# A change to a kernel

A Trainium2 kernel in raw Bass. Each change is traced through the code before it is run; then its result is given, and at the end why.

## The inputs

From the reference program:

~~~python
kernel_name = 'mk_flamingo_gated_d1_seqx_r4_893e5c'
~~~

The reference program's inputs, by name, type and shape:

~~~text
x: float32 [4, 512, 512]
itok_BxS_13_99985: int32 [4, 512]
ctx_2048: float32 [4, 512, 512]
g_xattn: float32 [1]
g_ffn: float32 [1]
L0_ffn_gate_W: float32 [6, 512]
L0_ffn_W1: float32 [6, 512, 352]
L0_ffn_b1: float32 [6, 352]
L0_ffn_W2: float32 [6, 352, 512]
L0_ffn_b2: float32 [6, 512]
~~~

## The kernel

This version passes the check below. Parts that the changes do not touch are left out, as marked.

~~~python
from contextlib import ExitStack
import math
import concourse.bass as bass
from concourse import mybir
FP32 = mybir.dt.float32
FP32R = mybir.dt.float32r
BF16 = mybir.dt.bfloat16
FP16 = mybir.dt.float16
I32 = mybir.dt.int32
U32 = mybir.dt.uint32
U16 = mybir.dt.uint16
ALU = mybir.AluOpType
ACT = mybir.ActivationFunctionType
AX_X = mybir.AxisListType.X
P = 128
EPS = 1e-5
VOCAB = 25000
def at_least(engine, sem, value):
    if not (isinstance(value, int) and value <= 0):
        engine.wait_ge(sem, value)
def wait_apart(engine, sem, value, counted):
    engine.wait_ge(sem, value)
    if not isinstance(value, int):
        engine.sem_inc(counted, 1)
class Chain:
    def __init__(self, engine, sem, counted):
        self.engine, self.sem, self.counted, self.at = engine, sem, counted, 0
    def sign(self, ins):
        self.at = self.at + 1
        ins.then_inc(self.sem, 1)
        return self.at
    def wait(self, count, apart=False):
        if apart:
            wait_apart(self.engine, self.sem, count, self.counted)
        else:
            self.engine.wait_ge(self.sem, count)
    def run(self, ins, apart=False):
        self.wait(self.sign(ins), apart)
def flamingo_kernel(nc, x, ids, ctx, g_xattn, g_ffn, gate_w, w1, b1, w2, b2, out):
    B, S, D = x.shape
    E = ctx.shape[0]
    F1 = ctx.shape[1]
    NE, _, F2 = w1.shape
    N = B * S
    KD = D // P
    DS = D + 2
    KF1 = F1 // P
    IDC = N // P
    FIRST_BY_POOL = 3
    FAR = 1024.0
    AFTER_ROWS = E - 1
    WARM = (30, 10, 9)
    TILES = N // P + E - 1
    RING = 8
    AHEAD = 4
    TT = S // P
    EARLY = TT + E - 1
    PREP = TILES - 7
    PAIRED = range(E + 1, TILES)
    LATER = TILES - E
    TURNED = E + 3
    BY_ACT = (0, 1)
    BY_DVE = tuple(n for n in range(E * KD) if n not in BY_ACT)
    FC = -(-F2 // P)
    MA = F2 - (FC - 1) * P
    MB = P - MA
    LW = F2 - MB - (FC - 1) * P
    TABLES = KD + 2 * FC + 1
    ORDER = (tuple(range(FC)), (0, FC - 1, 1))
    REST = (FC - 1) * P
    W1N = KD * P + KD * REST
    WN = W1N + FC * D
    PARTS = [slice(0, KD * P), slice(KD * P, W1N), slice(W1N, WN)]
    EXPERT_IDS = VOCAB // E
# ... lines 75 to 77 left out
    x1_rows = nc.dram_tensor("x1_scratch", [N + TILES * P, DS], FP32, kind="Internal").ap()
    with ExitStack() as stack:
        def sb(name, shape, dt=FP32):
            return stack.enter_context(nc.sbuf_tensor(name, shape, dt))
        def sem(name):
            return stack.enter_context(nc.semaphore(name))
        banks = [stack.enter_context(nc.psum_tensor(f"bank{i}", [P, 512], FP32)) for i in range(8)]
        hT_ps, aT_ps, y_ps, z_ps = banks[0:4]
        t_ps, hid_ps, o_ps = banks[0:2], (z_ps, y_ps), banks[4:8]
# ... lines 87 to 100 left out
        act_last = sb("act_last", [P, S])
        X1B = TT * DS
        CTX = E * KD * F1 * 4
        FIRST = [TT * D * 4, 2 * S * 4, KD * S * 4, KD * S * 4, X1B * 4]
        region = (nc.sbuf_base + 31) // 32 * 32
        sb("region", [P, (2 * CTX + sum(FIRST)) // 4])
        def at(name, shape, dt, offset):
            return nc.alloc_sbuf_tensor_at(name, shape, dt, offset=region + offset)
# ... lines 109 to 124 left out
        def turned(j):
            return TURNED <= j < TILES
        def hT_of(j):
            return (hT1_hi, hT1_lo) if j == 1 or (turned(j) and j % 2) else (hT_hi, hT_lo)
        def hT_bank(j):
            return aT_ps if j == 1 else hT_ps
        def z_bank(j):
            return y_ps if j == 0 else z_ps
# ... lines 133 to 137 left out
        def x1_of(b, start, size):
            return (x1_even, x1_odd, x1_third)[b % 3][:, start:start + size]
        def by_dma(b):
            return 1 < b < B
        def mix_bank(b):
            return t_ps[1] if b else o_ps[0]
        def rest_of(tensor, start, stop):
            return tensor[:, PARTS[1]].rearrange("p (k f) -> p k f", k=KD)[:, :, start:stop]
        def part_of(tensor, piece, s=0):
            if piece == 1:
                return rest_of(tensor, 0, P + LW if s else REST)
            if piece == 0:
                return tensor[:, PARTS[0]].rearrange("p (k f) -> p k f", k=KD)
            return tensor[:, PARTS[2]]
        def h2T_of(b, k):
            place = slice((b % 2) * (KD * S) + k * S, (b % 2) * (KD * S) + (k + 1) * S)
            if b == 0:
                place = slice(k * S, (k + 1) * S)
                return h2T_hi0[:, place], h2T_lo0[:, place]
            return ctx_hi[:, place], ctx_lo[:, place]
# ... lines 158 to 169 left out
        def ring_place(r, start, size):
            return x_eighth[:, start:start + size] if r == RING - 1 else x_ring[:, r * DS + start:r * DS + start + size]
        used = [IDC * 2 * TILES // 2]
        def table(*shape):
            start = used[0]
            used[0] = start + math.prod(shape)
            assert used[0] <= WN - D
            flat = w_raw[0][:, start:used[0]]
            if len(shape) == 1:
                return flat
            return flat.rearrange("p (a b) -> p a b", b=shape[1])
# ... lines 181 to 214 left out
        DIGITS = 2
        tile_hot = w_raw[0][:, 0:IDC * DIGITS * LATER // 2].bitcast(FP16).rearrange("p (c g j) -> p c g j", g=DIGITS, j=LATER)
        slot_hot = w_raw[1][:, 0:IDC * P // 2].bitcast(FP16).rearrange("p (c s) -> p c s", s=P)
        FIRST_AT = IDC * P // 2
# ... lines 219 to 289 left out
        hid_done, gelu_done, a2_ready = sem("hid_done"), sem("gelu_done"), sem("a2_ready")
        pair_done, o_done, o_taken, out_stored = sem("pair_done"), sem("o_done"), sem("o_taken"), sem("out_stored")
        pads_made, waited = sem("pads_made"), sem("waited")
        b1_padded, masks_made = sem("b1_padded"), sem("masks_made")
        half_copied, folded = sem("half_copied"), sem("folded")
# ... lines 295 to 303 left out
        def b1_of(s, c, rows, e):
            place = (KD + s * FC + c) * NE
            return tables[rows, place:place + NE][:, bass.ds(e, 1)]
        def halves_of(b, t):
            if b == B - 1 and t == TT - 1:
                return [slice(0, D // 2), slice(D // 2, D)]
            return [slice(0, D)]
        def store_rows(engine, b, t, cols, taken):
            engine.wait_ge(o_taken, taken + 1)
            engine.dma_start(out.rearrange("b s d -> (b s) d")[b * S + t * P:b * S + (t + 1) * P, cols],
                             x1_of(b, t * DS + cols.start, cols.stop - cols.start)).then_inc(out_stored, 16)
        primed = (o_taken, out_stored, gelu_done, a2_ready)
        def wait_primed(engine, sem, value):
            engine.wait_ge(sem, value + 1)
        def wait_pair(engine, b, s):
            if s == 0:
                engine.wait_ge(pair_done, b + 1)
            else:
                engine.wait_ge(o_done, TT * (b + 1))
        @block.sync
        def _(sp):
# ... lines 325 to 331 left out
            def load_x1(b):
                for t in range(TT):
                    sp.dma_start(x1_of(b, t * DS, DS),
                                 x1_rows[bass.ds(b * S + t * P, P), :]).then_inc(x1_here[t], 16)
            def load_experts(b):
# ... lines 337 to 341 left out
                def w1_cols(e, start, stop):
                    return w1[bass.ds(e, 1), :, start:stop].rearrange("o (k p) f -> p (o k) f", p=P)
                def w2_rows(e, start, stop):
                    return w2[bass.ds(e, 1), start:stop].rearrange("o f d -> (o f) d")
                def w2_blocks(e, start):
                    return w2[bass.ds(e, 1), start:start + full].rearrange("o (c p) d -> p (o c) d", p=P)
# ... lines 348 to 359 left out
                sp.dma_start(part_of(second, 0), w1_cols(two, MB, MB + P)).then_inc(w1_here[1], 16)
                sp.dma_start(rest_of(second, 0, P + LW), w1_cols(two, MB + P, F2)).then_inc(w1_rest_here[1], 16)
                for e, rows in ((one, (64, 65, 96)), (two, (66, 67, 97))):
                    for row in rows:
                        sp.dma_start(b2_rows[row:row + 1, :], b2[bass.ds(e, 1), :]).then_inc(w2_here[1], 16)
                sp.dma_start(blocks[1], w2_blocks(two, MB)).then_inc(w2_here[1], 16)
                for half in range(2):
                    sp.dma_start(second[half * LW:(half + 1) * LW, last], w2_rows(two, F2 - LW, F2)).then_inc(w2_here[1], 16)
            def store(b):
                for t in range(TT):
                    store_rows(sp, b, t, halves_of(b, t)[0], TT * b + t + 1)
            def turn_row_words(js):
                for j in js:
                    sp.wait_ge(row_words_made, j - TURNED + 1)
                    sp.dma_start_transpose(row_words_T[:, j % 2], row_words[:, j % 2].rearrange("p g d -> p (g d)")).then_inc(
                        row_words_turned[j % 2], 16)
# ... lines 376 to 383 left out
            def turn_words(b):
                for t in range(TT):
                    sp.wait_ge(words_made, TT * (b - 2) + t + 1)
                    if t == 0:
                        at_least(sp, first_joined, 2 * (b - 2))
                    sp.dma_start_transpose(words_T[:, t], words[:, t].rearrange("p g d -> p (g d)")).then_inc(words_turned[t], 16)
# ... lines 390 to 407 left out
        def _(pool):
# ... lines 409 to 434 left out
            pool.wait_ge(masks_made, 6)
            pool.tensor_tensor(bias_mask[:, 0:2], bias_mask[:, 0:2], bias_mix[:, 0:2], ALU.add).then_inc(masks_made, 1)
            pool.wait_ge(pslot_done, 1)
            for c in range(FIRST_BY_POOL):
# ... lines 439 to 444 left out
            def gather(j, r):
                pool.indirect_dma_start(ring_place(r, 0, D), None, x_rows,
                                        bass.IndirectOffsetOnAxis(get_rows[:, j:j + 1], 0)).then_inc(gathered[r], 16)
            def inverse_root(j):
                pool.wait_ge(ve_ready, j + 1)
                pool.tensor_tensor(rstd1[:, :], ve1[:, :], half[:, 0:1],
                                   ALU.pow).then_inc(rstd_ready, 1)
            def scatter(j, r):
                pool.wait_ge(x1_ready, j + 1)
                deviation = ring_place(r, DS - 1, 1)
                chain.run(pool.tensor_tensor(deviation, deviation, half[:, 0:1], ALU.pow), apart=True)
                pool.indirect_dma_start(x1_rows, bass.IndirectOffsetOnAxis(put_rows[:, j:j + 1], 0),
                                        ring_place(r, 0, DS), None).then_inc(scattered[r], 16)
            def landed(j):
                pool.wait_ge(scattered[j % RING], 16 * (j // RING) + 16)
                pool.sem_inc(tiles_landed, 1)
# ... lines 461 to 466 left out
            def by_expert(values):
                return values.unsqueeze(2).to_broadcast([P, E, IDC])
# ... lines 469 to 481 left out
            run(pool.tensor_tensor(ahead[:, :], jump[:, 0, :], jump[:, 1, :], ALU.add))
            pool.tensor_tensor(ptile[:, :], own_tile[:, :], ahead[:, :], ALU.add).then_inc(ptile_made, 1)
            inverse_root(E - 1)
            pool.wait_ge(routed, 2)
# ... lines 486 to 493 left out
            def exponents(b):
                pool.wait_ge(neg_max_ready, b + 1)
                pool.tensor_tensor(expo[:, :], euler[:, :], logit[:, :], ALU.pow).then_inc(expo_done, 1)
# ... lines 497 to 513 left out
            def round_w2(b):
                pool.wait_ge(w2_here[1], 16 * W2_DMAS[1] * (b + 1))
                wait_pair(pool, b - 1, 1)
                pool.tensor_copy(part_of(w_hi[1], 2, 1), part_of(w_raw[1], 2, 1)).then_inc(w2_rounded, 1)
            def join_first(b):
                pool.wait_ge(hid_done, 2 * FC * (b - 1))
                pool.wait_ge(words_turned[0], 16 * (b - 1))
                wait_primed(pool, a2_ready, 2 * FC * (b - 1) + 2)
                to = joined[b % 2][:, :].bitcast(U16).rearrange("p (k s g) -> p g k s", k=KD, g=2)
                for g in range(2):
                    pool.tensor_copy(to[:, g, :, 0:P], words_T[:, 0, g * KD:(g + 1) * KD]).then_inc(first_joined, 1)
# ... lines 525 to 530 left out
        def _(dve):
# ... lines 532 to 551 left out
            with nc.allow_low_precision(reason="counts up to the number of columns are exact in bfloat16"):
                dve.tensor_reduce(rowcnt[:, :], member[:, :, :], AX_X, ALU.add).then_inc(rowcnt_done, 1)
            flat = member[:, :, :].rearrange("p e c -> p (e c)")
            run(dve.tensor_tensor_scan(scan0[:, 1:1 + E * IDC], ones[:, 0:E * IDC], flat, 0.0, ALU.mult, ALU.add))
# ... lines 556 to 558 left out
            SHIFT = P.bit_length() - 1
            def by_expert(values):
                return values.unsqueeze(2).to_broadcast([P, E, IDC])
# ... lines 562 to 588 left out
            run(dve.tensor_tensor(ntile[:, E:2 * E], ntile[:, E:2 * E], ntile[:, 0:E], ALU.subtract))
            dve.tensor_tensor_scan(ends[:, :], ones[:, 0:2 * E], ntile[:, :], float(E), ALU.mult, ALU.add).then_inc(ext_made, 1)
            def rows_of(place, bank, size, signal):
                run(dve.scalar_tensor_tensor(unused[:, place], bank[:, size:2 * size], 1.0, slot[:, place], ALU.subtract, ALU.mult))
                run(dve.tensor_tensor(rows_f[:, place], bank[:, 0:size], unused[:, place], ALU.subtract))
                dve.tensor_scalar(get_rows[:, place], rows_f[:, place], float(N - 1), None, ALU.min).then_inc(signal, 1)
                dve.tensor_copy(put_rows[:, place], rows_f[:, place]).then_inc(signal, 1)
# ... lines 596 to 602 left out
            def ring_row(j, start, size):
                return ring_place(j % RING, start, size)
            def rows_statistics(j):
                dve.wait_ge(gathered[j % RING], 16 * (j // RING) + 16)
                run(dve.bn_stats(stats1[:, :], ring_row(j, 0, D)), apart=True)
                run(dve.bn_aggr(mv1[:, :], stats1[:, :]))
                dve.tensor_scalar(ve1[:, :], mv1[:, 1:2], EPS, None, ALU.add).then_inc(ve_ready, 1)
            def add(j, bank):
                dve.wait_ge(y_done, j + 1)
                place = ring_row(j, 0, D)
                dve.scalar_tensor_tensor(place, bank[:, :], tg[:, 0:1], place, ALU.mult, ALU.add).then_inc(y_taken, 1)
            def statistics(j):
                wait_apart(dve, y_taken, j + 1, waited)
                run(dve.bn_stats(stats2[:, :], ring_row(j, 0, D)), apart=True)
                run(dve.bn_aggr(mv2[:, :], stats2[:, :]))
                dve.tensor_tensor(ring_row(j, D, 2), mv2[:, :], eps_row[:, :], ALU.add).then_inc(x1_ready, 1)
            def residual(j, bank=y_ps):
                add(j, bank)
                statistics(j)
            def normalise(j):
                dve.wait_ge(rstd_ready, j + 1)
                at_least(dve, hT_done, min(j, TURNED))
                at_least(dve, row_words_made, j - TURNED)
                dve.tensor_scalar(h[:, :], ring_row(j, 0, D), mv1[:, 0:1], rstd1[:, :],
                                  ALU.subtract, ALU.mult).then_inc(h_ready, 1)
            def h_low(j):
                dve.wait_ge(hT_hi_done, j + 1)
                hi, lo = hT_of(j)
                source = hT_joined[j % 2] if turned(j) else hT_bank(j)
                dve.tensor_tensor(lo[:, :, :].rearrange("p k t -> p (k t)"), source[:, :],
                                  hi[:, :, :].rearrange("p k t -> p (k t)").bitcast(FP32),
                                  ALU.subtract).then_inc(hT_lo_done, 1)
            def a_low(j, bank=aT_ps, hi=aT_hi, lo=aT_lo):
                dve.wait_ge(aT_hi_done, j + 1)
                dve.tensor_tensor(lo[:, :, :].rearrange("p k t -> p (k t)"), bank[:, :],
                                  hi[:, :, :].rearrange("p k t -> p (k t)").bitcast(FP32),
                                  ALU.subtract).then_inc(aT_lo_done, 1)
            def up(j):
                dve.wait_ge(silu_done, j + 1)
                dve.tensor_tensor(a[:, :], z_bank(j)[:, :], a[:, :], ALU.mult).then_inc(a_ready, 1)
            def ctx_low(n):
                dve.wait_ge(ctx_hi_done, n + 1)
                dve.tensor_tensor(ctx_lo[:, n * F1:(n + 1) * F1], o_ps[n % 4][:, :],
                                  ctx_hi[:, n * F1:(n + 1) * F1].bitcast(FP32), ALU.subtract).then_inc(ctx_lo_done, 1)
# ... lines 647 to 682 left out
            chain.wait(ended_by)
            dve.scalar_tensor_tensor(te_i[:, :], ended[:, :, E - 1], -float(E), te[:, :], ALU.mult, ALU.add).then_inc(te_made, 1)
            residual(0)
            ctx_low(14)
# ... lines 687 to 689 left out
            def row_step(j, between=None):
                add(j - 2, y_ps)
                a_low(j - 1)
                if between:
# ... lines 694 to 702 left out
            for j in range(2, PREP):
# ... lines 704 to 707 left out
                if j == TURNED - 2:
                    add(j - 2, y_ps)
                    normalise(TURNED)
                    rows_statistics(j + 3)
# ... lines 712 to 716 left out
                if j in PAIRED or j + 1 in PAIRED:
                    if j not in PAIRED:
                        normalise(j + 1)
                    add(j - 2, y_ps)
                    rows_statistics(j + 2)
                    statistics(j - 2)
# ... lines 723 to 734 left out
            def ffn_normalise(b, ts=range(TT)):
                at_least(dve, h2T_done, KD * min(b, 2))
                at_least(dve, words_made, TT * (b - 2))
                for t in ts:
                    dve.wait_ge(x1_here[t], 16 * b + 16)
                    dve.tensor_scalar(h2[:, t * D:(t + 1) * D], x1_of(b, t * DS, D), x1_of(b, t * DS + D, 1),
                                      x1_of(b, t * DS + D + 1, 1), ALU.subtract, ALU.mult).then_inc(h2_ready, 1)
            def ffn_h_low(b, banks, ks=range(KD)):
                for k in ks:
                    dve.wait_ge(h2T_hi_done, KD * b + k + 1)
                    hi, lo = h2T_of(b, k)
                    turned = joined[b % 2][:, k * S:(k + 1) * S] if by_dma(b) else banks[k % len(banks)][:, :]
                    dve.tensor_tensor(lo, turned, hi.bitcast(FP32), ALU.subtract).then_inc(h2T_lo_done, 1)
            def scale_logits(b):
                dve.wait_ge(logit_done, b + 1)
                run(dve.tensor_scalar(logit[:, :], t_ps[0][0:1, 0:NE], 1.0 / S, None, ALU.mult))
                run(dve.tensor_reduce(neg_max[:, :], logit[:, :], AX_X, ALU.max, negate=True))
                dve.tensor_scalar(logit[:, :], logit[:, :], neg_max[:, 0:1], None, ALU.add).then_inc(neg_max_ready, 1)
            def choose(b):
                dve.wait_ge(expo_done, b + 1)
                run(dve.tensor_reduce(esum[:, :], expo[:, :], AX_X, ALU.add))
                run(dve.reciprocal(einv[:, :], esum[:, :]))
                run(dve.tensor_scalar(prob[:, 0:NE], expo[:, :], einv[:, 0:1], None, ALU.mult), apart=True)
                run(dve.max(top[:, :], prob[:, :]), apart=True)
                dve.max_index(top_idx[:, :], top[:, :], prob[:, :]).then_inc(gate_ready, 1)
            def mixing(b):
                run(dve.tensor_tensor(tsum[:, :], top[:, 0:1], top[:, 1:2], ALU.add))
                run(dve.reciprocal(tinv[:, :], tsum[:, :]))
                run(dve.tensor_scalar(mix1[:, 0:2], top[:, 0:2], tinv[:, 0:1], tg[0:1, 1:2], ALU.mult, ALU.mult))
                run(dve.tensor_copy(mix1[:, 2:4].bitcast(FP32R), mix1[:, 0:2]))
                dve.tensor_tensor(mix1[:, 4:6], mix1[:, 0:2], mix1[:, 2:4], ALU.subtract).then_inc(mix1_ready, 1)
            def spread_mix(b):
                dve.wait_ge(mix_spread, b + 1)
                spread, at = mix_bank(b), (b % 2) * 3
                dve.tensor_copy(mix[:, at:at + 2], spread[:, 0:2])
                dve.tensor_copy(mix[0:MA, at + 2:at + 3], spread[0:MA, 0:1])
                dve.tensor_copy(mix[MA:P, at + 2:at + 3], spread[MA:P, 1:2])
                run(dve.tensor_tensor(bias_mix[LW:P, :], spread[LW:P, 2:6], bias_mask[LW:P, :], ALU.mult))
                dve.tensor_reduce(bias_of[LW:P, b % 2:b % 2 + 1], bias_mix[LW:P, :], AX_X, ALU.add).then_inc(mix_ready, 1)
            def split_low(b, s, piece):
                dve.wait_ge(hi_done[s], len(PARTS) * b + piece + 1)
                if s == 1 and piece == 2 and by_dma(b + 1):
                    dve.wait_ge(w2_rounded, b)
                raw, hi, lo = w_raw[s], w_hi[s], w_lo[s]
                if s == 0 or piece == 0:
                    dve.tensor_tensor(part_of(lo, piece), part_of(raw, piece), part_of(hi, piece).bitcast(FP32),
                                      ALU.subtract).then_inc(lo_done[s], 1)
                elif piece == 1:
                    dve.tensor_tensor(rest_of(hi, P + LW, REST), rest_of(raw, P, P + LW), rest_of(hi, P, P + LW).bitcast(FP32),
                                      ALU.subtract)
                    dve.tensor_tensor(rest_of(lo, 0, P), rest_of(raw, 0, P), rest_of(hi, 0, P).bitcast(FP32),
                                      ALU.subtract).then_inc(lo_done[s], 1)
                else:
                    dve.tensor_tensor(lo[:, W1N:WN - D], raw[:, W1N:WN - D], hi[:, W1N:WN - D].bitcast(FP32),
                                      ALU.subtract).then_inc(lo_done[s], 1)
            def split_low_last(b):
                dve.wait_ge(hi_done[1], len(PARTS) * (b + 1))
                if by_dma(b + 1):
                    dve.wait_ge(w2_rounded, b)
                raw, hi, lo = w_raw[1], w_hi[1], w_lo[1]
                last = slice(WN - D, WN)
                dve.tensor_tensor(lo[MA:P, last], b2_rows[MA:P, :], lo[MA:P, last].bitcast(FP32), ALU.subtract)
                dve.tensor_tensor(lo[0:LW, last], raw[0:LW, last], hi[0:LW, last].bitcast(FP32), ALU.subtract)
            def fold(b):
                dve.wait_ge(half_copied, b + 1)
                bank = hid_ps[(FC + ORDER[1].index(FC - 1)) % 2]
                dve.tensor_tensor(act[0:LW, 0, :], bank[0:LW, :], act[0:LW, 0, :], ALU.add).then_inc(folded, 1)
            def fill_bias(b):
                dve.tensor_scalar(a2_lo[LW:P, FC - 1, :].rearrange("p (t s) -> p t s", s=P),
                                  ones[LW:P, :].unsqueeze(1).to_broadcast([P - LW, TT, P]),
                                  bias_of[LW:P, b % 2:b % 2 + 1], None, ALU.mult)
            def weigh_last(b):
                dve.wait_ge(gelu_done, (2 * b + 1) * FC + ORDER[1].index(FC - 1) + 2)
                w = mix[0:LW, (b % 2) * 3 + 1:(b % 2) * 3 + 2]
                src = act_last[0:LW, :]
                c = FC - 1
                run(dve.tensor_scalar(a2_hi[0:LW, c, :], src, w, None, ALU.mult))
                dve.tensor_scalar(a2_lo[0:LW, c, :], src, w, None, ALU.mult)
                dve.scalar_tensor_tensor(a2_hi[LW:P, c, :], src, w, a2_hi[0:LW, c, :].bitcast(FP32),
                                         ALU.mult, ALU.subtract).then_inc(a2_ready, 1)
            def weigh(b, s, c):
                dve.wait_ge(gelu_done, (2 * b + s) * FC + ORDER[s].index(c) + 2)
                if 2 * b + s > 0:
                    wait_pair(dve, *divmod(2 * b + s - 1, 2))
                if s == 0 and c == 0:
                    dve.wait_ge(mix_ready, b + 1)
                src = act[:, c % 2, :] if c < FC - 1 else act_last[:, :]
                column = (b % 2) * 3 + (s if c < FC - 1 else 2)
                w = mix[:, column:column + 1]
                run(dve.tensor_scalar(a2_hi[:, c, :], src, w, None, ALU.mult))
                dve.scalar_tensor_tensor(a2_lo[:, c, :], src, w, a2_hi[:, c, :].bitcast(FP32),
                                         ALU.mult, ALU.subtract).then_inc(a2_ready, 1)
            def finish(b):
                for t in range(TT):
                    dve.wait_ge(o_done, TT * b + t + 1)
                    for cols in halves_of(b, t):
                        place = x1_of(b, t * DS + cols.start, cols.stop - cols.start)
                        dve.tensor_tensor(place, o_ps[t][:, cols], place, ALU.add).then_inc(o_taken, 1)
            for j in range(PREP, TILES):
                row_step(j, (lambda: scale_logits(0)) if j == PREP + 4 else None)
# ... lines 835 to 849 left out
            residual(TILES - 2)
            residual(TILES - 1, aT_ps)
            split_low(0, 0, 2)
            def batch(b, more):
                joined_ahead = by_dma(b + 1)
                weigh(b, 0, 0)
                weigh(b, 0, 1)
                split_low(b, 1, 0)
                split_low(b, 1, 1)
                if joined_ahead:
                    split_low_last(b)
                weigh(b, 0, 2)
                if joined_ahead:
                    split_low(b, 1, 2)
                else:
                    if more:
                        ffn_normalise(b + 1)
                    split_low_last(b)
                if more:
                    ffn_h_low(b + 1, t_ps)
                    scale_logits(b + 1)
                if not joined_ahead:
                    split_low(b, 1, 2)
                if more:
                    choose(b + 1)
                    mixing(b + 1)
                weigh(b, 1, 0)
                fill_bias(b)
                fold(b)
                if by_dma(b + 2):
                    ffn_normalise(b + 2, range(0, TT // 2))
                weigh_last(b)
                weigh(b, 1, 1)
                if by_dma(b + 2):
                    ffn_normalise(b + 2, range(TT // 2, TT))
                if more:
                    spread_mix(b + 1)
                    for piece in range(len(PARTS)):
                        split_low(b + 1, 0, piece)
                finish(b)
            for b in range(0, B - 1):
                batch(b, True)
            batch(B - 1, False)
        @block.scalar
        def _(sc):
            sc.dma_start(gates_in[:, 0:1], g_xattn.rearrange("(o n) -> o n", o=1)).then_inc(gates_here, 16)
            sc.dma_start(gates_in[:, 1:2], g_ffn.rearrange("(o n) -> o n", o=1)).then_inc(gates_here, 16)
            sc.dma_start(gw_rows[:, :], gate_w).then_inc(gw_here, 16)
            sc.dma_start(b1_rows[:, MA:MA + F2], b1).then_inc(gw_here, 16)
            def h_high(j):
                sc.wait_ge(hT_done, j + 1)
                at_least(sc, z_done, j if j > 1 else 0)
                sc.activation(hT_of(j)[0][:, :, :].rearrange("p k t -> p (k t)"), hT_bank(j)[:, :], ACT.Copy).then_inc(hT_hi_done, 1)
            def a_high(j):
                sc.wait_ge(aT_done, j + 1)
                at_least(sc, y_done, j)
                sc.activation(aT_hi[:, :, :].rearrange("p k t -> p (k t)"), aT_ps[:, :], ACT.Copy).then_inc(aT_hi_done, 1)
            def silu_of(j):
                sc.wait_ge(z_done, j + 1)
                sc.activation(a[:, :], z_bank(j)[:, :], ACT.Silu).then_inc(silu_done, 1)
            warming = Chain(sc, warmed, waited)
            def bring_tables(function):
                warming.run(sc.activation(warm[:, :], tg[0:1, :], function))
            def ctx_high(n):
                sc.wait_ge(ctxT_done, n + 1)
                sc.activation(ctx_hi[:, n * F1:(n + 1) * F1], o_ps[n % 4][:, :], ACT.Copy).then_inc(ctx_hi_done, 1)
            def ctx_low_alone(n):
                sc.wait_ge(ctx_rest_done, BY_ACT.index(n) + 1)
                sc.activation(ctx_lo[:, n * F1:(n + 1) * F1], o_ps[n % 4][:, :], ACT.Copy).then_inc(ctx_lo_by_act, 1)
            sc.wait_ge(tanh_in, 1)
            sc.activation(tg[:, :], z_ps[:, 0:2], ACT.Tanh).then_inc(tg_done, 1)
# ... lines 921 to 930 left out
            sc.wait_ge(gwT_done, 1)
            sc.activation(tables[:, :], y_ps[:, 0:TABLES * NE], ACT.Copy).then_inc(gwT_copied, 1)
            for n in range(8, 11):
                ctx_high(n)
# ... lines 935 to 943 left out
            def part_row(j):
                sc.wait_ge(h_ready, j + 1)
                at_least(sc, row_words_turned[j % 2], 16 * ((j - TURNED) // 2))
                sc.activation(row_words[:, j % 2], h[:, :].bitcast(U16).rearrange("p (d g) -> p g d", g=2),
                              ACT.Copy).then_inc(row_words_made, 1)
            def join_row(j):
                sc.wait_ge(row_words_turned[j % 2], 16 * ((j - TURNED) // 2 + 1))
                sc.wait_ge(z_done, j - 1)
                to = hT_joined[j % 2][:, :].bitcast(U16).rearrange("p (k s g) -> p g k s", k=KD, g=2)
                sc.activation(to, row_words_T[:, j % 2].rearrange("p (g k) s -> p g k s", g=2), ACT.Copy).then_inc(row_words_joined, 1)
                sc.wait_ge(row_words_joined, j - TURNED + 1)
                sc.activation(hT_of(j)[0][:, :, :].rearrange("p k t -> p (k t)"), hT_joined[j % 2][:, :], ACT.Copy).then_inc(hT_hi_done, 1)
            def tile_step(j, between=None):
                a_high(j - 1)
# ... lines 958 to 964 left out
                if j + 1 < TURNED:
                    h_high(j + 1)
                if j >= TURNED - 2 and turned(j + 3):
                    part_row(j + 3)
            for j in range(2, PREP):
                tile_step(j)
            def ffn_h_high(b, banks, ks=range(KD)):
                for k in ks:
                    if by_dma(b):
                        turned = joined[b % 2][:, k * S:(k + 1) * S]
                    else:
                        sc.wait_ge(h2T_done, KD * b + k + 1)
                        turned = banks[k % len(banks)][:, :]
                    sc.activation(h2T_of(b, k)[0], turned,
                                  ACT.Identity, accum_out=hsum[:, k:k + 1]).then_inc(h2T_hi_done, 1)
            def part_words(b, ts):
                for t in ts:
                    sc.wait_ge(h2_ready, TT * b + t + 1)
                    if b > 2:
                        sc.wait_ge(words_turned[t], 16 * (b - 2))
                    sc.activation(words[:, t], h2[:, t * D:(t + 1) * D].bitcast(U16).rearrange("p (d g) -> p g d", g=2),
                                  ACT.Copy).then_inc(words_made, 1)
            def join_words(b, ts):
                for t in ts:
                    sc.wait_ge(words_turned[t], 16 * (b - 1))
                    to = joined[b % 2][:, :].bitcast(U16).rearrange("p (k s g) -> p g k s", k=KD, g=2)
                    sc.activation(to[:, :, :, t * P:(t + 1) * P], words_T[:, t].rearrange("p (g k) s -> p g k s", g=2),
                                  ACT.Copy).then_inc(words_joined, 1)
            def split_high(b, s, piece):
                here, each = ((w1_here[s], 16), (w1_rest_here[s], 16 * W1_REST_DMAS[s]), (w2_here[s], 16 * W2_DMAS[s]))[piece]
                sc.wait_ge(here, each * (b + 1))
                if b > 0:
                    wait_pair(sc, b - 1, s)
                if s == 1 and piece == 2:
                    copied = sc.activation(w_lo[1][LW:P, WN - D:WN], b2_rows[LW:P, :], ACT.Copy)
                    if by_dma(b + 1):
                        copied.then_inc(hi_done[1], 1)
                        return
                sc.activation(part_of(w_hi[s], piece, s), part_of(w_raw[s], piece, s), ACT.Copy).then_inc(hi_done[s], 1)
            def gelu_of(b, s, c, chosen):
                k = s * FC + ORDER[s].index(c)
                wait_primed(sc, a2_ready, 2 * FC * b + max(k - FC + 1, 0))
                if c < FC - 1:
                    sc.wait_ge(hid_done, 2 * FC * b + k + 1)
                    sc.activation(act[:, c % 2, :], hid_ps[k % 2][:, :], ACT.Gelu,
                                  bias=b1_of(s, c, slice(0, P), chosen[s])).then_inc(gelu_done, 1)
                elif s == 0:
                    sc.wait_ge(hid_done, 2 * FC * b + k + 1)
                    sc.activation(act_last[0:MA, :], hid_ps[k % 2][0:MA, :], ACT.Gelu, bias=b1_of(0, c, slice(0, MA), chosen[0]))
                    sc.activation(act_last[MA:P, :], hid_ps[k % 2][MA:P, :], ACT.Gelu,
                                  bias=b1_of(1, FC, slice(MA, P), chosen[1])).then_inc(gelu_done, 1)
                else:
                    sc.wait_ge(hid_done, 2 * FC * b + k + 1)
                    wait_primed(sc, a2_ready, (2 * b + 1) * FC + 1)
                    sc.activation(act[0:LW, 0, :], hid_ps[k % 2][LW:P, :], ACT.Copy).then_inc(half_copied, 1)
                    sc.wait_ge(folded, b + 1)
                    sc.activation(act_last[0:LW, :], act[0:LW, 0, :], ACT.Gelu,
                                  bias=b1_of(1, c, slice(0, LW), chosen[1])).then_inc(gelu_done, 1)
            for j in range(PREP, TILES):
                if j == PREP + 3:
                    tile_step(j, lambda: ffn_h_high(0, o_ps, [2]))
                    ffn_h_high(0, o_ps, [3])
                else:
                    tile_step(j)
                if j == PREP + 2:
                    ffn_h_high(0, o_ps, [0, 1])
            split_high(0, 0, 0)
            split_high(0, 0, 1)
            sc.wait_ge(aT_done, TILES)
            sc.activation(hT_hi[:, :, :].rearrange("p k t -> p (k t)"), hT_ps[:, :], ACT.Copy).then_inc(aT_hi_done, 1)
            split_high(0, 0, 2)
            sc.wait_ge(tiles_landed, 2 * RING)
            sc.wait_ge(gwT_copied, 1)
            def batch(b, more):
                bring_tables(ACT.Gelu)
                wait_apart(sc, gate_ready, b + 1, waited)
                chosen = [sc.value_load(top_idx[0:1, s:s + 1], min_val=0, max_val=NE - 1) for s in range(2)]
                joined_ahead = by_dma(b + 1)
                gelu_of(b, 0, 0, chosen)
                split_high(b, 1, 0)
                split_high(b, 1, 1)
                gelu_of(b, 0, 1, chosen)
                split_high(b, 1, 2)
                if joined_ahead:
# ... lines 1049 to 1071 left out
        def _(pe):
            def warm_up(count, bank=o_ps[3]):
                for _ in range(count):
                    pe.transpose(bank[:, 0:P], ident[:, :], ident[:, :])
            pe.wait_ge(ones_made, 1)
            for _ in range(WARM[0]):
# ... lines 1078 to 1084 left out
            def spread_gates():
                pe.wait_ge(gates_here, 32)
                pe.matmul(z_ps[:, 0:2], ones[0:1, :], gates_in[0:1, :], start=True, stop=True).then_inc(tanh_in, 1)
            def turn_small_tables():
                pe.wait_ge(gw_here, 32)
                for k in range(KD):
                    pe.transpose(y_ps[:, k * NE:(k + 1) * NE], gw_rows[:, k * P:(k + 1) * P], ident[0:NE, 0:NE])
                pe.wait_ge(b1_padded, 2)
                starts = [MA, MA + P, MA + 2 * P, MA + MB, MA + MB + P, MA + MB + 2 * P, 0]
                for c, start in enumerate(starts):
                    last = pe.transpose(y_ps[:, (KD + c) * NE:(KD + c + 1) * NE], b1_rows[:, start:start + P], ident[0:NE, 0:NE])
                last.then_inc(gwT_done, 1)
            def invert(bank, slots, tiles, size):
                for c in range(IDC):
                    last = pe.matmul(bank[:, 0:DIGITS * size], slots[:, c, :],
                                     tiles[:, c].rearrange("p g j -> p (g j)"), start=(c == 0), stop=(c == IDC - 1))
                return last
            def split_product(dst, stationary, moving, first, last):
                s_hi, s_lo = stationary
                m_hi, m_lo = moving
                pe.matmul(dst, s_hi, m_lo, start=first, stop=False)
                pe.matmul(dst, s_hi, m_hi, start=False, stop=False)
                return pe.matmul(dst, s_lo, m_hi, start=False, stop=last)
            def transpose_h(j):
                pe.wait_ge(h_ready, j + 1)
                at_least(pe, hT_lo_done, j if j > 1 else 0)
                for k in range(KD):
                    last = pe.transpose(hT_bank(j)[:, k * P:(k + 1) * P], h[:, k * P:(k + 1) * P], ident[:, :])
                last.then_inc(hT_done, 1)
            def transpose_a(j, bank=aT_ps):
                pe.wait_ge(a_ready, j + 1)
                if j == 0:
                    pe.wait_ge(hT_lo_done, 2)
                at_least(pe, aT_lo_done, j)
                for k in range(KF1):
                    last = pe.transpose(bank[:, k * P:(k + 1) * P], a[:, k * P:(k + 1) * P], ident[:, :])
                last.then_inc(aT_done, 1)
            def expert_of(j):
                return j if j < E else pe.value_load(te_i[0:1, bass.ds(j - E, 1)], min_val=0, max_val=E - 1)
            def expert_product(e, dst, src_hi, src_lo, lo_done, count, first_wait=None, middle=None, between=None):
                def product(k, src, weights, first, last):
                    return pe.matmul(dst[:, :], src[:, k, :], weights[:, bass.ds(e * (KD * F1) + k * F1, F1)],
                                     start=first, stop=last)
# ... lines 1128 to 1136 left out
                for k in range(KD):
                    if between and k == KD - 1:
                        between()
                    last = product(k, src_lo, ctx_hi, False, k == KD - 1)
                return last
            def by_act_until(n):
                return sum(m < n for m in BY_ACT)
            def by_dve_until(n):
                return sum(m < n for m in BY_DVE)
            def first_product(j, e, middle=None):
                def low_context():
                    pe.wait_ge(ctx_lo_by_act, by_act_until((j + 1) * KD))
                    pe.wait_ge(ctx_lo_done, by_dve_until((j + 1) * KD))
                pe.wait_ge(hT_hi_done, j + 1)
                at_least(pe, a_ready, j if j > 1 else 0)
                if j < E:
                    pe.wait_ge(ctx_hi_done, (j + 1) * KD)
                hi, lo = hT_of(j)
                expert_product(e, z_bank(j), hi, lo, hT_lo_done, j + 1, low_context if j < E else None,
                               middle).then_inc(z_done, 1)
            def second_product(j, e, between=None):
                pe.wait_ge(aT_hi_done, j + 1)
                at_least(pe, y_taken, j)
                expert_product(e, y_ps, aT_hi, aT_lo, aT_lo_done, j + 1, between=between).then_inc(y_done, 1)
            def transpose_ctx(n):
                e, k = divmod(n, KD)
                if k == 0:
                    pe.wait_ge(ctx_here[e], 16)
                if n >= 4 and n - 4 in BY_ACT:
                    pe.wait_ge(ctx_lo_by_act, by_act_until(n - 3))
                elif n >= 4:
                    pe.wait_ge(ctx_lo_done, by_dve_until(n - 3))
                for m in range(KF1):
                    last = pe.transpose(o_ps[n % 4][:, m * P:(m + 1) * P], raw_ctx[:, e, m, k * P:(k + 1) * P], ident[:, :])
                last.then_inc(ctxT_done, 1)
            def rest_of_ctx(n):
                pe.wait_ge(neg_ident_made, 1)
                pe.wait_ge(ctx_hi_done, n + 1)
                e, k = divmod(n, KD)
                for m in range(KF1):
                    pe.matmul(o_ps[n % 4][:, m * P:(m + 1) * P], raw_ctx[:, e, m, k * P:(k + 1) * P],
                              ident[:, :], is_transpose=True, start=(m == 0), stop=False)
                pe.matmul(o_ps[n % 4][:, :], neg_ident[:, :], ctx_hi[:, n * F1:(n + 1) * F1],
                          start=False, stop=True).then_inc(ctx_rest_done, 1)
# ... lines 1181 to 1213 left out
            def tile_step(j):
                if j == E:
                    pe.wait_ge(te_made, 1)
                e_before, e = expert_of(j - 1), expert_of(j)
                transpose_a(j - 1)
                if j in PAIRED and not turned(j + 1):
                    transpose_h(j + 1)
                first_product(j, e)
                if j not in PAIRED:
                    transpose_h(j + 1)
                second_product(j - 1, e_before)
            for j in range(2, PREP):
                tile_step(j)
            def transpose_h2(b, ks):
                pe.wait_ge(h2_ready, TT * b + TT)
                for k in ks:
                    if k == 1:
                        pe.wait_ge(mix_ready, b)
                    pe.wait_ge(h2T_lo_done, KD * b + max(k - 1, 0))
                    for t in range(TT):
                        last = pe.transpose(t_ps[k % 2][:, t * P:(t + 1) * P],
                                            h2[:, t * D + k * P:t * D + (k + 1) * P], ident[:, :])
                    last.then_inc(h2T_done, 1)
            def transpose_first_h2():
                pe.wait_ge(h2_ready, TT)
                for k in range(KD):
                    for t in range(TT):
                        last = pe.transpose(o_ps[k][:, t * P:(t + 1) * P],
                                            h2[:, t * D + k * P:t * D + (k + 1) * P], ident[:, :])
                    last.then_inc(h2T_done, 1)
            def logits(b):
                if isinstance(b, int) and b == 0:
                    pe.wait_ge(h2T_hi_done, KD)
                    pe.wait_ge(hT_lo_done, TURNED)
                else:
                    pe.wait_ge(h2T_hi_done, KD * b + KD)
                    if by_dma(b):
                        pe.wait_ge(neg_max_ready, b)
                    else:
                        pe.wait_ge(h2T_lo_done, KD * b + KD - 1)
                for k in range(KD):
                    last = pe.matmul(t_ps[0][0:1, 0:NE], hsum[:, k:k + 1], gwT[:, k, :], start=(k == 0), stop=(k == KD - 1))
                last.then_inc(logit_done, 1)
            def spread_mix(b):
                pe.wait_ge(mix1_ready, b + 1)
                if by_dma(b):
                    pe.wait_ge(mix_ready, b)
                pe.matmul(mix_bank(b)[:, 0:6], ones[0:1, :], mix1[:, :], start=True, stop=True).then_inc(mix_spread, 1)
            def hidden_block(b, s, c, k):
# ... lines 1263 to 1266 left out
                col0 = k * P if c == 0 else KD * P + k * REST + (c - 1) * P
                bank = hid_ps[(s * FC + ORDER[s].index(c)) % 2]
                if s == 1 and c == FC - 1:
                    h_hi, h_lo = h2T_of(b, k)
                    both, high = w_hi[1][:, col0:col0 + P], w_hi[1][:, col0:col0 + LW]
                    if k < KD - 1:
                        pe.matmul(bank[:, :], both, h_hi, start=(k == 0), stop=False)
                    last = pe.matmul(bank[0:LW, :], high, h_lo, start=False, stop=False)
                    if k == KD - 1:
                        last = pe.matmul(bank[:, :], both, h_hi, start=False, stop=True)
                    return last
                return split_product(bank[:, :], (w_hi[s][:, col0:col0 + P], w_lo[s][:, col0:col0 + P]),
                                     h2T_of(b, k), k == 0, k == KD - 1)
            def hidden(b, s, more=False):
                for n, c in enumerate(ORDER[s]):
                    k6 = s * FC + n
                    wait_primed(pe, gelu_done, 2 * FC * b + max(k6 - 1, 0))
                    for k in range(1 if b == 0 and k6 == 0 else 0, KD):
                        last = hidden_block(b, s, c, k)
                        if more and b == 0 and n == 0 and k == 1:
                            logits(b + 1)
                    last.then_inc(hid_done, 1)
                    if more and n == FC - 1:
                        spread_mix(b + 1)
            def output(b, s, cs, ts=range(TT)):
                pe.wait_ge(lo_done[s], len(PARTS) * (b + 1))
                for c in cs:
                    pe.wait_ge(a2_ready, (2 * b + s) * FC + ORDER[s].index(c) + 2)
                if s == 0 and cs[0] == 0:
                    wait_primed(pe, o_taken, TT * b)
                for t in ts:
                    for c in cs:
                        place = slice(W1N + c * D, W1N + (c + 1) * D)
                        a2 = (a2_hi[:, c, t * P:(t + 1) * P], a2_lo[:, c, t * P:(t + 1) * P])
                        if s == 1 and c == FC - 1:
                            pe.matmul(o_ps[t][:, :], a2[0], w_hi[1][:, place], start=False, stop=False)
                            last = pe.matmul(o_ps[t][:, :], a2[1], w_lo[1][:, place], start=False, stop=False)
                        else:
                            last = split_product(o_ps[t][:, :], a2, (w_hi[s][:, place], w_lo[s][:, place]),
                                                 s == 0 and c == 0, s == 1 and c == ORDER[1][-1])
                    if s == 1 and cs[-1] == ORDER[1][-1]:
                        last.then_inc(o_done, 1)
                return last
            e_before, e = expert_of(PREP - 1), expert_of(PREP)
            for j in range(PREP, TILES):
                if j == PREP + 4:
                    logits(0)
                transpose_a(j - 1)
                first_product(j, e)
                if j == TILES - 1:
                    pe.wait_ge(h2T_lo_done, 1)
                    spread_mix(0)
                if j + 1 < TILES:
                    if j == PREP + 2:
                        transpose_first_h2()
                    second_product(j - 1, e_before)
                    e_before, e = e, expert_of(j + 1)
                else:
                    second_product(j - 1, e_before, lambda: transpose_a(TILES - 1, hT_ps))
            pe.wait_ge(a_ready, TILES)
            hidden_block(0, 0, 0, 0)
            pe.wait_ge(aT_hi_done, TILES)
            expert_product(e, aT_ps, hT_hi, hT_lo, aT_lo_done, TILES).then_inc(y_done, 1)
            pe.wait_ge(y_taken, TILES - 1)
            full = list(range(FC - 1))
            def batch(b, more):
                hidden(b, 0)
                output(b, 0, full)
                output(b, 0, [FC - 1], range(0, TT // 2))
                if more and not by_dma(b + 1):
                    transpose_h2(b + 1, (0, 1))
                output(b, 0, [FC - 1], range(TT // 2, TT)).then_inc(pair_done, 1)
                if more and b > 0:
                    logits(b + 1)
                elif more:
                    transpose_h2(b + 1, (2, 3))
                hidden(b, 1, more)
                for c in ORDER[1]:
                    output(b, 1, [c])
            for b in range(0, B - 1):
                batch(b, True)
            batch(B - 1, False)
_INS = ["x", "itok_BxS_13_99985", "ctx_2048", "g_xattn", "g_ffn", "L0_ffn_gate_W", "L0_ffn_W1", "L0_ffn_b1",
        "L0_ffn_W2", "L0_ffn_b2"]
def kernel(**inputs):
    import numpy as _np
    import concourse.bacc as _bacc
    from concourse import mybir as _mybir
    from concourse.bass_utils import run_bass_kernel_spmd as _run
    nc = _bacc.Bacc("TRN2", target_bir_lowering=False, num_devices=1)
    arrays, args = {}, []
    for name in _INS:
        a = _np.ascontiguousarray(inputs[name])
        arrays[f"in_{name}"] = a
        args.append(nc.dram_tensor(f"in_{name}", a.shape, _mybir.dt.from_np(a.dtype), kind="ExternalInput").ap())
    shape = inputs["x"].shape
    args.append(nc.dram_tensor("out_0", shape, _mybir.dt.float32, kind="ExternalOutput").ap())
    flamingo_kernel(nc, *args)
    r = _run(nc, [arrays], core_ids=[0])
    return r.results[0]["out_0"]
~~~

## The check

Each version is built for the chip and then run in the instruction-level simulator with its race detector on. The run must end, and the outputs must be finite and agree with the reference within bounds. A version can fail by a data race, a semaphore race, a deadlock, NaN or inf, wrong values, a read of memory that it has not written, or a refusal by the build. The simulator fills memory that was never written with NaN and refuses most reads of bytes that still belong to an earlier tile.

## Change 1, to the kernel above

~~~diff
--- before.py
+++ after.py
@@ -798,7 +798,7 @@
             def fold(b):
                 dve.wait_ge(half_copied, b + 1)
                 bank = hid_ps[(FC + ORDER[1].index(FC - 1)) % 2]
-                dve.tensor_tensor(act[0:LW, 0, :], bank[0:LW, :], act[0:LW, 0, :], ALU.add).then_inc(folded, 1)
+                dve.tensor_tensor(act[0:LW, 1, :], bank[0:LW, :], act[0:LW, 1, :], ALU.add).then_inc(folded, 1)
             def fill_bias(b):
                 dve.tensor_scalar(a2_lo[LW:P, FC - 1, :].rearrange("p (t s) -> p t s", s=P),
                                   ones[LW:P, :].unsqueeze(1).to_broadcast([P - LW, TT, P]),
@@ -874,11 +874,11 @@
                     choose(b + 1)
                     mixing(b + 1)
                 weigh(b, 1, 0)
+                fold(b)
                 fill_bias(b)
-                fold(b)
+                weigh_last(b)
                 if by_dma(b + 2):
                     ffn_normalise(b + 2, range(0, TT // 2))
-                weigh_last(b)
                 weigh(b, 1, 1)
                 if by_dma(b + 2):
                     ffn_normalise(b + 2, range(TT // 2, TT))
@@ -1015,10 +1015,9 @@
                                   bias=b1_of(1, FC, slice(MA, P), chosen[1])).then_inc(gelu_done, 1)
                 else:
                     sc.wait_ge(hid_done, 2 * FC * b + k + 1)
-                    wait_primed(sc, a2_ready, (2 * b + 1) * FC + 1)
-                    sc.activation(act[0:LW, 0, :], hid_ps[k % 2][LW:P, :], ACT.Copy).then_inc(half_copied, 1)
+                    sc.activation(act[0:LW, 1, :], hid_ps[k % 2][LW:P, :], ACT.Copy).then_inc(half_copied, 1)
                     sc.wait_ge(folded, b + 1)
-                    sc.activation(act_last[0:LW, :], act[0:LW, 0, :], ACT.Gelu,
+                    sc.activation(act_last[0:LW, :], act[0:LW, 1, :], ACT.Gelu,
                                   bias=b1_of(1, c, slice(0, LW), chosen[1])).then_inc(gelu_done, 1)
             for j in range(PREP, TILES):
                 if j == PREP + 3:
@@ -1333,9 +1332,9 @@
                 hidden(b, 0)
                 output(b, 0, full)
                 output(b, 0, [FC - 1], range(0, TT // 2))
+                output(b, 0, [FC - 1], range(TT // 2, TT)).then_inc(pair_done, 1)
                 if more and not by_dma(b + 1):
                     transpose_h2(b + 1, (0, 1))
-                output(b, 0, [FC - 1], range(TT // 2, TT)).then_inc(pair_done, 1)
                 if more and b > 0:
                     logits(b + 1)
                 elif more:
~~~

### Trace

**Step 1: the hunks.**
- `fold(b)`: `act` slot 0 becomes slot 1 on rows 0:LW. It still reads `hid_ps` and still increments `folded`.
- DVE `batch`: fold now precedes `fill_bias`, and `weigh_last` precedes the first-half `ffn_normalise(b + 2)`.
- `gelu_of`, last branch: the copy and the Gelu use slot 1, and the wait on `a2_ready` at `(2 * b + 1) * FC + 1` is removed.
- PE `batch`: the second half of `output(b, 0, [FC - 1])`, with `pair_done`, now precedes `transpose_h2(b + 1, (0, 1))`.

**Step 2: constants.** The seven `starts` equal 2*FC+1, so FC=3. `ORDER[1]` is (0, 2, 1), giving k=3, 4, 5. Rows LW:P copied to 0:LW give LW=64, hence MA=96. `a2_ready` starts primed at 1 and gains six per batch: 6b+2 after weigh(b,0,0), 6b+3 after (0,1), 6b+4 after (0,2), 6b+5 after (1,0).

**Step 3: can the copy overwrite slot 1 before weigh(b,0,1) has read it?** For k=4 the remaining wait is `wait_primed(sc, a2_ready, 2 * FC * b + max(k - FC + 1, 0))`, which is 6b+2+1 = 6b+3. For b=0 that is 3, reached exactly when weigh(0,0,1) signs. For b=1 it is 9. Slot 1's earlier reader is closed by that line.

**Step 4: the removed wait also protected `act_last`.** weigh(b,0,2) reads `act_last[:, :]`, and the k=4 Gelu writes `act_last[0:LW]`. The old threshold, 6b+5, covered it; the new one does not. However, `sc.wait_ge(folded, b + 1)` stands before that Gelu, and fold follows weigh(b,0,2) and weigh(b,1,0) in the DVE stream. The Trainium skill gives the VectorE and ScalarE queues as strict FIFO. The reads therefore finish before `folded` rises. Slot 0, read by weigh(b,1,0), is no longer touched here; its next writer is gelu_of(b+1,0,0), waiting for 6(b+1)+1.

**Step 5: slot 1's next writer.** The k=5 Gelu writes `act[:, 1, :]`. The k=4 Gelu has just read rows 0:64 of it on the same engine, without a semaphore wait between them. This is a write after an in-order read on a strict FIFO queue, and each element is read before a later instruction can write there. The copy and fold writes lie before the `folded` wait. weigh(b,1,1) waits `gelu_done` at 6b+3+2+2 = 6b+7, so it reads the k=5 result, not folded data.

**Step 6: PSUM.** k=4 uses `hid_ps[0]`. The copy waits `hid_done` 6b+5; fold reads that bank after `half_copied`, and ACT then waits for `folded`. PE is meanwhile in `hid_ps[1]`. Its next write to bank 0, k6=0 of batch b+1, needs `gelu_done` 6(b+1)+1, after fold. No collision arises.

**Step 7: the DVE reordering.** Does `fill_bias` still precede the signal that releases PE? Yes: fold, `fill_bias`, `weigh_last`. Its overwrite of `a2_lo` rows LW:P is behind weigh(b,1,0)'s `wait_pair`, which is pair_done b+1. `weigh_last` waits for `gelu_done` 6b+6, the k=4 Gelu. Could ACT be waiting for `h2_ready` first? Fold already required the ACT copy before any `ffn_normalise(b + 2)`, and copy, `folded` wait and Gelu are adjacent in `gelu_of`. No new cycle forms, even though lines 1049-1071 of `batch` are left out.

**Step 8: fold's operands.** Rows 0:64, one PSUM and one SBUF input, the same shapes as before; only the free offset differs. It is legal.

**Step 9: the PE move.** The transpose condition holds only for b=0, since `by_dma` is true for 1<b<B. The moved output waits `lo_done[0]` 3 and `a2_ready` 4, both already met by the first half. It writes the `o_ps` banks of the later t values, while the transposes write `t_ps`, so accumulation groups are not mixed. Did `pair_done` formerly vouch for the transposes? Printed readers of the transposes in `t_ps` wait `h2T_done`, directly or through `h2T_hi_done`, and `ffn_normalise(2)` waits `h2T_done` 8 before overwriting `h2`. Printed `wait_pair` users guard weights and `a2`, whose last PE readers are in the output itself. transpose_h2(1) waits `h2_ready` 8, produced after weigh(0,0,2) without needing the transposes. Left-out parts of `load_experts` may also wait on the pair; they are not judged.

**Step 10: forecast.** No fault was found. The riskiest new access is the copy into `act[0:LW, 1, :]` without the old wait, closed by the first `wait_primed` of `gelu_of` at 6b+3; `act_last` is closed by the `folded` wait. The remaining risk is the unsignalled ACT read-then-write of slot 1 and the unseen declarations. The version should pass.

Verdict before the run: it passes the check (chance of passing: 86 in 100).

### Result

The version failed with a data race.

~~~text
RaceCondition: Single-core race (core 0)
WRITE(act_53) without proper synchronization with prior op READ(act_53) which is Activation instruction #129, but this WRITE is only synchronized with Activation instructions through #128.
Prior Instruction I-2204 : ACT Activation out=[dt.float32@act_last_set:[[512, 64], [1, 512]]] in=[dt.float32@act_53_set+512:[[1024, 64], [1, 512]], dt.float32@tables_set:R[Activation_tmp_2202][[66, 64], [1, 1]], 1, 0] func=ActivationFunctionType.Gelu  update:S[gelu_done]++1
Current Instruction I-2213 : ACT Activation out=[dt.float32@act_53_set+512:[[1024, 128], [1, 512]]] in=[dt.float32@bank2_set:[[512, 128], [1, 512]], dt.float32@tables_set:R[Activation_tmp_2211][[66, 128], [1, 1]], 1, 0] func=ActivationFunctionType.Gelu  update:S[gelu_done]++1
~~~

## Trying a fix

Step 5 of the trace named the pair but called it safe. In the message, I-2204 is the k=4 Gelu: Activation instruction #129, reading `act[0:LW, 1, :]` into `act_last`. I-2213 is the k=5 Gelu, writing all 128 rows of slot 1. Its waits order it only after #128. The wait on `a2_ready` is for 6b+4, signed by weigh(b,0,2), and `folded` precedes the k=4 read, so neither covers that read. Queue order is not taken as completion. The moved slot in the change's Gelu line set this off; with slot 0 the two Gelus touched different halves. A repair that keeps slot 1 must make k=5 wait for the completion of k=4. `gelu_done` is 6b+6 then, counting the priming 1. A wait at the writer keeps slot 1 and leaves work between the Gelus free.

~~~diff
--- before.py
+++ after.py
@@ -1007,4 +1007,6 @@
                 if c < FC - 1:
                     sc.wait_ge(hid_done, 2 * FC * b + k + 1)
+                    if k == 2 * FC - 1:
+                        wait_primed(sc, gelu_done, 2 * FC * b + k)
                     sc.activation(act[:, c % 2, :], hid_ps[k % 2][:, :], ACT.Gelu,
                                   bias=b1_of(s, c, slice(0, P), chosen[s])).then_inc(gelu_done, 1)
~~~

The new wait asks for `gelu_done` 6b+6, which the k=4 Gelu supplies and nothing before it can. That Gelu is already issued and depends on nothing after the wait, so no deadlock follows; the k=5 increment is ordered after the wait. The copy into slot 1 stays behind weigh(b,0,1), and `act_last` behind `folded`. What remains is a second fault in the moved PE output, where left-out users of `pair_done` cannot be read. Chance of passing: 87 in 100.

The patched version passed the check.

The pass confirms that waiting for the k=4 Gelu cures the race and hides no second fault that the check can see; the patched version was not run on a chip. The whole change stays. The patch gives up only the overlap of the two Gelus. Whether any work lies between them is in left-out lines of ACT's `batch`. The moved PE output was not tested alone.

## Why change 1 failed

The message gives the rule for this engine: queue order on ScalarE does not order an activation's read before a later activation's write. In the passing kernel, slot 0, which k=4 read, was next written by gelu_of(b+1,0,0), whose `a2_ready` wait at 6b+7 covers weigh(b,1,1), after the k=4 Gelu. The Trainium skill (TensorE: Matmul & The Clock Gate) gives ScalarE's queue as strict FIFO. Neither the failing nor the patched version was run on a chip, so harm there is not shown.

The trace in hindsight. Step 5 went wrong. It found the exact pair "without a semaphore wait between them", and then closed it with "a write after an in-order read on a strict FIFO queue". That took queue order for completion order. The further claim, that each element is read before a later instruction can write there, has no printed line behind it.

The printed code showed the gap. Besides `a2_ready`, k=5 waits for `hid_done` 6b+6, and that carries only `gelu_done` 6b+5, the k=3 Gelu, through `wait_primed(pe, gelu_done, 2 * FC * b + max(k6 - 1, 0))`. The k=4 Gelu is one higher. Code such as `warming.run` and the wait on `row_words_joined` also waits on ScalarE's own semaphore.

Step 10 named this access as remaining risk but still forecast a pass. The recounted semaphore values of steps 2, 3, 6 and 7 hold.

To carry over. When a change moves a temporary into another slot of a double buffer, find the slot's next writer and count whether its waits order it after the completion of the last reader, even if both run on one engine.
